# A change to a kernel

A Trainium2 kernel in raw Bass. Each change is traced through the code before it is run; then its result is given, and at the end why.

## The inputs

From the reference program:

~~~python
kernel_name = 'mk_seq_postln_d1_jaxref_r4_b4b142'
~~~

The reference program's inputs, by name, type and shape:

~~~text
L0_attn_x: float32 [1, 4096, 256]
L0_attn_norm_w: float32 [2, 256]
L0_attn_in_proj_w: float32 [2, 1024, 256]
L0_attn_conv_w: float32 [2, 512, 4]
L0_attn_conv_b: float32 [2, 512]
L0_attn_x_proj_w: float32 [2, 48, 512]
L0_attn_dt_w: float32 [2, 512, 16]
L0_attn_dt_b: float32 [2, 512]
L0_attn_A_log: float32 [2, 512, 16]
L0_attn_Dp: float32 [2, 512]
L0_attn_out_w: float32 [2, 256, 512]
L0_ffn_choice_w: float32 [8, 256]
L0_ffn_w1: float32 [8, 256, 512]
L0_ffn_w2: float32 [8, 512, 256]
~~~

## The kernel

This version passes the check below. Parts that the changes do not touch are left out, as marked.

~~~python
from contextlib import ExitStack
import concourse.bass as bass
from concourse import mybir
F32 = mybir.dt.float32
BF16 = mybir.dt.bfloat16
U32 = mybir.dt.uint32
ALU = mybir.AluOpType
ACT = mybir.ActivationFunctionType
AXX = mybir.AxisListType.X
P = 128
T = 4096
D = 256
DK = D // P
E = 512
ET = E // P
N = 16
R = 16
TAPS = 4
# ... lines 19 to 21 left out
TC = 256
NC = T // TC
BT = 64
NB = TC // BT
TJ = TC // P
KV = BT + 64
HN = 8
NU = ET * NB
DBC = 96
# ... lines 31 to 37 stand in the diff
P_DTB = P_CB + ET
P_DP = P_DTB + ET
P_ALL = P_DP + ET
NX = 8
CAP = T * 2 // NX
F = 512
FK = F // P
TT = T // P
CG = CAP // P
GRP = 8
NG = TT // GRP
VALS = 5
# ... lines 50 to 53 left out
def take_waits(eng, waited):
    eng.sem_inc(waited, 1)
def load_exp_ln(nc, act):
    act.add_instruction(mybir.InstLoadActFuncSet(
        name=nc.get_next_instruction_name(), engine=mybir.EngineType.Activation, act_func_set_id=EXP_LN_SET))
def unit(u):
    return divmod(u, NB)
# ... lines 61 to 67 stand in the diff
    return JOBS * g + 5
# ... lines 69 to 75 stand in the diff
    with ExitStack() as ctx:
        def sb(name, shape, dt=F32):
            return ctx.enter_context(nc.sbuf_tensor(name, shape, dt))
        def ps(name, shape, dt=F32):
            return ctx.enter_context(nc.psum_tensor(name, shape, dt))
        def sem(name):
            return ctx.enter_context(nc.semaphore(name))
        c_dram = nc.dram_tensor("c_rows", [2, NB, N, BT], F32, kind="Internal").ap()
# ... lines 84 to 88 left out
        rate = sb("rate", [P, ET, N])
        ident = sb("ident", [P, P])
        tri = sb("tri", [BT, BT])
        zcol = sb("zcol", [P, NB * N])
# ... lines 93 to 95 left out
        xnT = [sb(f"xnT{q}", [P, DK, TC]) for q in range(2)]
        tmp1 = sb("tmp1", [P, ET * TC])
        t1 = tmp1[:, :].rearrange("p (e t) -> p e t", e=ET)
        tmp3 = sb("tmp3", [P, ET * (TC + TAPS - 1)])
        xb = tmp3[:, :].rearrange("p (e t) -> p e t", e=ET)
        t3 = tmp3[:, 0:ET * TC].rearrange("p (e t) -> p e t", e=ET)
        eps_col = sb("eps_col", [P, 1])
        one_col = sb("one_col", [P, 1])
        halo = sb("halo", [P, ET, TAPS - 1])
        xc = [sb(f"xc{q}", [P, ET, TC]) for q in range(2)]
        sz = [sb(f"sz{q}", [P, ET, TC]) for q in range(2)]
        dl = [sb(f"dl{q}", [P, ET, TC]) for q in range(2)]
        dbc = sb("dbc", [DBC, TC])
        mv = [[sb(f"mv{q}{b}", [KV, N, BT]) for b in range(NB)] for q in range(2)]
        ut = [[sb(f"ut{q}{b}", [KV, E]) for b in range(NB)] for q in range(2)]
        da = [sb(f"da{e}", [P, NB, N, BT]) for e in range(ET)]
        a0 = [sb(f"a0{e}", [P, NB, N]) for e in range(ET)]
        cb = sb("cb", [P, NB, N * BT])
        skip = sb("skip", [P, ET, P])
        wdiag = sb("wdiag", [P, ET, TAPS, P])
        junk = sb("junk", [P, TJ, D])
        first = sb("first", [P, ET, N])
        hlast = sb("hlast", [P, ET, N])
        y = [sb(f"y{q}", [P, ET, TC]) for q in range(2)]
        xo = sb("xo", [P, TJ, D])
        x_all = [da[e][:].rearrange("p b n t -> p (b n t)").rearrange("p (j d) -> p j d", d=D)
                 for e in range(2)]
        pv = [ps(f"pv{s}", [P, N, BT]) for s in range(2)]
        pp = [ps(f"pp{s}", [P, 2, TC]) for s in range(2)]
        flat = [t[:].rearrange("p e t -> p (e t)") for t in pp]
        pY = ps("pY", [P, 512])
        pD = ps("pD", [P, 512])
        s = {n: sem("s_" + n) for n in (
            "x_copied", "const_loaded", "x0_loaded0", "x0_loaded1", "squared", "ssq_done",
            "w_loaded", "sqrt_done", "rstd_done", "rate", "zeroed", "x_loaded", "xn_done",
            "halo_done", "proj_done", "proj_read",
            "xc_done", "exp_neg_done", "one_plus_done", "correction_done", "ln_done", "sum_done",
# ... lines 133 to 142 stand in the diff
                prologue(l)
                front(l * NC, 0, 0)
                main(l * NC, 0, 0)
                main(l * NC + 1, 1, 1)
                with eng.Fori(0, (NC - 2 - tail) // 2) as i:
                    for j in range(2):
                        main(l * NC + 2 * i + 2 + j, 2 + j, 2 * i + 2 + j)
                for c in range(NC - tail, NC):
                    main(l * NC + c, c, c)
                post(l * NC + NC - 1, NC - 1, NC - 1)
        AHEAD = {"own": 0, "front": 1, "pre": 2, "back": -1, "late": -2}
        def there(kind, c):
            return 0 <= c + AHEAD[kind] <= NC - 1
        def slots(items, g, c, cc):
            table = {}
            for slot, kind, f in items:
                if there(kind, c):
                    d = AHEAD[kind]
                    table.setdefault(slot, []).append(lambda f=f, d=d: f(g + d, c + d, cc + d))
            return table
        @block.sync
        def _(sp):
            sp.dma_start(ident[:], ins["ident"]).then_inc(s["const_loaded"], 16)
            sp.dma_start(tri[:], ins["tri"]).then_inc(s["const_loaded"], 16)
            for q in range(2):
                for b in range(NB):
                    sp.dma_start(mv[q][b][BT:KV, :, :], ins["carry"]).then_inc(s["const_loaded"], 16)
            sp.wait_ge(s["x0_loaded1"], 16)
            sp.dma_start(seq[0:2 * TC, :], ins["x"][0:2 * TC, :]).then_inc(s["x_copied"], 16)
            sp.wait_ge(s["x_copied"], 16)
            def load_x(g, c, cc):
                if c:
                    sp.wait_ge(s["proj_done"], job_xt(g - 1, c - 1) + 1)
                    take_waits(sp, s["waited_sp"])
                sp.dma_start(x_in[:], seq[bass.ds(g * TC, TC), :].rearrange(
                    "(j p) d -> p j d", p=P)).then_inc(s["x_loaded"], 16)
            def store_c(g, c, cc):
                q = c % 2
                sp.wait_ge(s["proj_read"], job_xp(g) + 1)
                take_waits(sp, s["waited_sp"])
                sp.dma_start(c_dram[q].rearrange("b n t -> n b t"),
                             dbc[C_ROW:C_ROW + N, :].rearrange("n (b t) -> n b t", b=NB)
                             ).then_inc(s["c_stored"], 16)
            def load_c(g, c, cc):
                q = c % 2
                sp.wait_ge(s["c_stored"], 16 * g + 16)
                take_waits(sp, s["waited_sp"])
                for b in range(NB):
                    if c:
                        sp.wait_ge(s["p_done"], NU * (g - 1) + (ET - 1) * NB + b + 1)
                        take_waits(sp, s["waited_sp"])
                    sp.dma_start(cb[:, b, :], c_dram[q, b].rearrange("n t -> (n t)")
                                 .partition_broadcast(P)).then_inc(cb_loaded[b], 16)
            def load_xo(g, c, cc):
                if c:
                    sp.wait_ge(s["xo_stored"], 16 * g)
                    take_waits(sp, s["waited_sp"])
                    sp.wait_ge(s["sq_done"], g)
                    take_waits(sp, s["waited_sp"])
                sp.dma_start(xo[:], seq[bass.ds(g * TC, TC), :].rearrange(
                    "(j p) d -> p j d", p=P)).then_inc(s["xo_loaded"], 16)
            def store_xo(g, c, cc):
                sp.wait_ge(s["xo_done"], g + 1)
                take_waits(sp, s["waited_sp"])
                sp.dma_start(seq[bass.ds((g + NC) * TC, TC), :].rearrange(
                    "(j p) d -> p j d", p=P), xo[:]).then_inc(s["xo_stored"], 16)
            def prologue(l):
                sp.wait_ge(s["xo_stored"], l * (16 * NC))
                take_waits(sp, s["waited_sp"])
                sp.wait_ge(s["sq_done"], l * NC)
                take_waits(sp, s["waited_sp"])
# ... lines 214 to 223 left out
            items = [("front", store_c),
# ... lines 225 to 228 left out
            def main(g, c, cc):
# ... lines 230 to 233 left out
            def front(g, c, cc):
# ... lines 235 to 238 left out
                sp.wait_ge(s["rest_copied"], 16)
                take_waits(sp, s["waited_sp"])
                load_x(g + 2, 2, 2)
            def post(g, c, cc):
                store_xo(g - 1, c - 1, cc - 1)
                load_xo(g, c, cc)
                store_xo(g, c, cc)
            layers(sp, prologue, front, main, post, tail=4)
            sp.wait_ge(s["xo_stored"], 16 * NC * NL)
# ... lines 248 to 250 left out
        def _(act):
# ... lines 252 to 258 left out
            def prologue(l):
                act.wait_ge(s["padded"], 2 * NB)
                act.wait_ge(s["ssq_done"], TT // 2 + 1)
                act.wait_ge(s["sq_done"], l * NC)
# ... lines 263 to 267 left out
                for e in range(ET):
                    act.activation(skip[:, e, :], ident[:], ACT.Copy,
                                   scale=prm[:, P_DP + e:P_DP + e + 1]).then_inc(s["skip_set"], 1)
                    for k in range(TAPS):
                        act.activation(wdiag[:, e, k, :], ident[:], ACT.Copy,
                                       scale=prm[:, P_CW + e * TAPS + k:P_CW + e * TAPS + k + 1]
                                       ).then_inc(s["skip_set"], 1)
# ... lines 275 to 277 left out
            def x_norm(g, c, cc):
# ... lines 279 to 283 left out
            def halo_front(g, c, cc):
                if c == 0:
                    act.wait_ge(s["zeroed"], 1)
                    act.activation(xb[:, :, 0:TAPS - 1], zcol[:, 0:ET * (TAPS - 1)].rearrange(
                        "p (e t) -> p e t", e=ET), ACT.Copy).then_inc(s["halo_done"], 1)
                else:
                    act.wait_ge(s["dl_done"], g)
                    act.wait_ge(s["halo_set"], g)
                    act.activation(xb[:, :, 0:TAPS - 1], halo[:], ACT.Copy).then_inc(s["halo_done"], 1)
            def xnT_scale(g, c, cc):
                q, j = c % 2, job_xt(g, c)
                slot = job_xt(0, c) % 2
                if c >= 2:
                    act.wait_ge(s["proj_done"], job_z(g - 2, c - 2, 1) + 1)
                act.wait_ge(s["proj_done"], j + 1)
# ... lines 299 to 301 left out
                i.then_inc(s["proj_read"], 1)
            def xb_copy(i):
                def f(g, c, cc):
                    slot = job_x(0, c, i) % 2
                    act.wait_ge(s["proj_done"], job_x(g, c, i) + 1)
                    act.activation(xb[:, 2 * i:2 * i + 2, TAPS - 1:TAPS - 1 + TC], pp[slot][:], ACT.Copy
                                   ).then_inc(s["proj_read"], 1)
                return f
            def z_silu(i):
                def f(g, c, cc):
                    q, slot = c % 2, job_z(0, c, i) % 2
                    if i == 0 and c >= 2:
                        act.wait_ge(s["gate_done"], ET * (g - 1))
                    act.wait_ge(s["proj_done"], job_z(g, c, i) + 1)
                    act.activation(sz[q][:, 2 * i:2 * i + 2, :], pp[slot][:], ACT.Silu
                                   ).then_inc(s["proj_read"], 1)
                return f
            def halo_keep(g, c, cc):
                act.wait_ge(s["proj_read"], job_x(g, c, 1) + 1)
                act.wait_ge(s["halo_done"], g + 1)
                act.activation(halo[:], xb[:, :, TC:TC + TAPS - 1], ACT.Copy).then_inc(s["halo_set"], 1)
            def conv_out(i):
                def f(g, c, cc):
                    slot = job_conv(0, c, i) % 2
                    act.wait_ge(s["proj_done"], job_conv(g, c, i) + 1)
                    for e in range(2):
                        et = 2 * i + e
                        o = act.activation(t1[:, et, :], pp[slot][:, e, :], ACT.Identity,
                                           bias=prm[:, P_CB + et:P_CB + et + 1])
                    o.then_inc(s["proj_read"], 1)
                return f
            def xc_silu(g, c, cc):
                q = c % 2
                act.wait_ge(s["proj_read"], job_conv(g, c, 1) + 1)
                if c >= 2:
                    act.wait_ge(s["skip_done"], ET * (g - 1))
                act.activation(xc[q][:], t1, ACT.Silu).then_inc(s["xc_done"], 1)
            def exp_ln(g, c, cc):
                load_exp_ln(nc, act)
            def dbc_copy(g, c, cc):
                act.wait_ge(s["proj_done"], job_xp(g) + 1)
                if c:
                    act.wait_ge(s["c_stored"], 16 * g)
                act.activation(dbc[:], flat[job_xp(0) % 2][0:DBC, 0:TC], ACT.Copy).then_inc(s["proj_read"], 1)
            def softplus_in(g, c, cc):
# ... lines 347 to 350 left out
                for i in range(2):
                    j = job_dt(0, i)
                    act.wait_ge(s["proj_done"], job_dt(g, i) + 1)
                    for e in range(2):
                        et = 2 * i + e
                        bias = prm[:, P_DTB + et:P_DTB + et + 1]
                        act.activation(t1[:, et, :], pp[j % 2][:, e, :], ACT.Abs, bias=bias)
                        last = act.activation(dl[q][:, et, :], pp[j % 2][:, e, :], ACT.Relu, bias=bias)
                    last.then_inc(s["proj_read"], 1)
                act.wait_ge(s["proj_read"], job_dt(g, 1) + 1)
# ... lines 361 to 363 left out
            def softplus_ln(g, c, cc):
# ... lines 365 to 367 left out
            def ut_copy(b):
                def f(g, c, cc):
                    q, j = c % 2, job_u(0, c, b)
                    if b == 0 and c >= 2:
                        act.wait_ge(s["v_done"], NU * (g - 1))
                    act.wait_ge(s["proj_done"], job_u(g, c, b) + 1)
                    rows = BT if (b == 0 and c == 0) else BT + N
                    act.activation(ut[q][b][0:rows, :], flat[j % 2][0:rows, :], ACT.Copy
                                   ).then_inc(s["proj_read"], 1)
                return f
            def exps(et, n0, n1):
                def f(g, c, cc):
                    q = c % 2
                    if n0 == 0:
                        act.wait_ge(s["dl_done"], g + 1)
                        if c:
                            act.wait_ge(s["nsum_done"], ET * (g - 1) + et + 1)
                    for n in range(n0, n1):
                        ins_ = act.activation(da[et][:, :, n, :], dl[q][:, et, :].rearrange(
                            "p (b t) -> p b t", b=NB), ACT.Exp, scale=rate[:, et, n:n + 1])
                    if n1 == N:
                        ins_.then_inc(s["exp_done"], 1)
                        act.wait_ge(s["exp_done"], ET * g + et + 1)
                        act.activation(a0[et][:], da[et][:, :, :, 0], ACT.Copy).then_inc(s["a0_copied"], 1)
                        act.wait_ge(s["a0_copied"], ET * g + et + 1)
                        act.activation(da[et][:, :, :, 0], zcol[:].rearrange("p (b n) -> p b n", b=NB),
                                       ACT.Copy).then_inc(s["a_done"], 1)
                return f
            def square(g, c, cc):
                act.wait_ge(s["xo_done"], g + 1)
                for j in range(TJ):
                    i = act.activation(junk[:, j, :], xo[:, j, :], ACT.Square,
# ... lines 400 to 418 stand in the diff
                     ("own", exp_ln),
# ... lines 420 to 449 stand in the diff
                        d = AHEAD[kind]
                        f(g + d, c + d, cc + d)
            def post(g, c, cc):
                square(g - 1, c - 1, cc - 1)
                square(g, c, cc)
            layers(act, prologue, front, main, post)
        @block.tensor
        def _(pe):
            pe.wait_ge(s["const_loaded"], CONSTS)
            pe.wait_ge(s["padded"], 2 * NB)
            def prologue(l):
                pe.wait_ge(s["w_loaded"], W_ALL * (l + 1))
                pe.wait_ge(s["zeroed"], 3 * l + 4)
                pe.wait_ge(s["skip_set"], ET * (1 + TAPS) * (l + 1))
            def ring(job, first):
                if first > 1:
                    pe.wait_ge(s["proj_read"], job - 1)
                return first % 2
            def x_transpose(g, c, cc):
                slot = ring(job_xt(g, c), job_xt(0, c) if c == 0 else 2 + job_xt(0, c) % 2)
                pe.wait_ge(s["xn_done"], g + 1)
                for k in range(DK):
                    for j in range(TJ):
                        i = pe.transpose(pp[slot][:, k, j * P:(j + 1) * P],
                                         x_in[:, j, k * P:(k + 1) * P], ident[:])
                i.then_inc(s["proj_done"], 1)
            def project(slot, q, m0):
                for e in range(2):
                    m = m0 + e * P
                    for k in range(DK):
                        mm = pe.matmul(pp[slot][:, e, :], w_in[:, k, m:m + P], xnT[q][:, k, :],
                                       start=(k == 0), stop=(k == DK - 1))
                mm.then_inc(s["proj_done"], 1)
            def x_part(i):
                def f(g, c, cc):
                    j = job_x(0, c, i)
                    slot = ring(job_x(g, c, i), j if c == 0 else 2 + j % 2)
                    if i == 0:
# ... lines 488 to 504 stand in the diff
                    slot = ring(job_z(g, c, i), job_z(0, c, i))
                    project(slot, c % 2, E + 2 * i * P)
                return f
            def x_proj(g, c, cc):
                q, slot = c % 2, ring(job_xp(g), job_xp(0))
                pe.wait_ge(s["xc_done"], g + 1)
                for e in range(ET):
                    mm = pe.matmul(flat[slot][0:DBC, 0:TC], w_xp[:, e, :], xc[q][:, e, :],
                                   start=(e == 0), stop=(e == ET - 1))
                mm.then_inc(s["proj_done"], 1)
            def dt_proj(g, c, cc):
                pe.wait_ge(s["proj_read"], job_xp(g) + 1)
                for i in range(2):
                    slot = ring(job_dt(g, i), job_dt(0, i))
                    for e in range(2):
                        m = (2 * i + e) * P
                        mm = pe.matmul(pp[slot][:, e, :], w_dt[:, m:m + P], dbc[:],
                                       start=True, stop=True)
                    mm.then_inc(s["proj_done"], 1)
            def b_transpose(g, c, cc):
                pe.wait_ge(s["proj_read"], job_xp(g) + 1)
                if c >= 3:
                    pe.wait_ge(s["xo_done"], g - 2)
                take_waits(pe, s["waited_pe"])
                for b in range(NB):
                    mm = pe.transpose(pD[0:BT, b * DBC:(b + 1) * DBC], dbc[:, b * BT:(b + 1) * BT],
                                      ident[0:DBC, 0:DBC])
                mm.then_inc(s["bT_done"], 1)
            def u_block(b):
                def f(g, c, cc):
                    q, slot = c % 2, ring(job_u(g, c, b), job_u(0, c, b))
                    if b == 0:
                        pe.wait_ge(s["u_done"], g + 1)
                    else:
                        pe.wait_ge(s["moving_done"], NB * g + b)
                    take_waits(pe, s["waited_pe"])
                    for e in range(ET):
                        mm = pe.transpose(flat[slot][0:BT, e * P:(e + 1) * P], t1[:, e, b * BT:(b + 1) * BT],
                                          ident[:])
                    if c or b:
                        from_q, from_b = (q, b - 1) if b else (1 - q, NB - 1)
                        pe.wait_ge(s["proj_read"], (job_u(g, c, b - 1) if b else job_u(g - 1, c - 1, NB - 1)) + 1)
                        mm = pe.matmul(flat[slot][BT:BT + N, :], mv[from_q][from_b][:, :, BT - 1],
                                       ut[from_q][from_b][:], start=True, stop=True)
                    mm.then_inc(s["proj_done"], 1)
                return f
            def v_unit(g, c, u):
                q = c % 2
                et, b = unit(u)
                if et == 0:
                    pe.wait_ge(s["proj_read"], job_u(g, c, b) + 1)
                    pe.wait_ge(s["moving_done"], NB * g + b + 1)
                for h in range(N // HN):
                    if c or u >= 2:
                        pe.wait_ge(s["scan_done"], 2 * NU * g + 2 * u - 3 + h)
# ... lines 560 to 580 stand in the diff
                    q = c % 2
                    if j == 0:
                        pe.wait_ge(s["gate_done"], ET * (g + 1))
                        if c == NC - 1:
                            pe.wait_ge(s["xo_done"], g)
                        else:
                            pe.wait_ge(s["moving_done"], NB * (g + (2 if c == NC - 2 else 3)))
                    for e in range(ET):
                        mm = pe.matmul(pD[:, j * D:(j + 1) * D], y[q][:, e, j * P:(j + 1) * P],
                                       w_out[:, e, :], start=(e == 0), stop=(e == ET - 1))
                    if j == TJ - 1:
# ... lines 592 to 631 stand in the diff
                    v_unit(g, c, u)
# ... lines 633 to 643 stand in the diff
        @block.vector
        def _(dve):
            dve.memset(eps_col[:], EPS)
            dve.memset(one_col[:], 1.0)
            dve.memset(zcol[:], 0.0).then_inc(s["zeroed"], 1)
            dve.wait_ge(s["x0_loaded1"], 16)
            dve.tensor_tensor(x_all[1], x_all[1], x_all[1], ALU.mult).then_inc(s["squared"], 1)
            dve.wait_ge(s["squared"], 1)
            dve.tensor_reduce(ssq[:, TT // 2:TT], x_all[1], AXX, ALU.add).then_inc(s["ssq_done"], 1)
            def prologue(l):
                dve.wait_ge(s["sqrt_done"], l + 1)
                dve.reciprocal(rstd[:], rstd[:]).then_inc(s["rstd_done"], 1)
                dve.wait_ge(s["padded"], 2 * NB)
# ... lines 657 to 661 left out
            def step_size(g, c, cc):
                q = c % 2
                dve.wait_ge(s["ln_done"], g + 1)
                dve.scalar_tensor_tensor(t3, t3, -1.0, t1, ALU.add, ALU.subtract
# ... lines 666 to 669 left out
            def step_input(g, c, cc):
# ... lines 671 to 673 left out
                if c:
                    dve.wait_ge(s["proj_done"], job_u(g - 1, c - 1, NB - 1) + 1)
                dve.scalar_tensor_tensor(t1, dl[q][:], -U_FLOOR, xc[q][:], ALU.min, ALU.mult
                                         ).then_inc(s["u_done"], 1)
            def moving(b):
                def f(g, c, cc):
                    q = c % 2
                    if b == 0:
                        dve.wait_ge(s["bT_done"], g + 1)
                        if c >= 2:
                            dve.wait_ge(s["v_done"], NU * (g - 1))
                    bT = pD[0:BT, b * DBC + B_ROW:b * DBC + B_ROW + N]
                    dve.tensor_tensor(mv[q][b][0:BT, :, :],
                                      tri[:].rearrange("p (o t) -> p o t", o=1).broadcast_to([BT, N, BT]),
                                      bT.rearrange("p (n o) -> p n o", o=1).broadcast_to([BT, N, BT]),
                                      ALU.mult).then_inc(s["moving_done"], 1)
                return f
            def scan_unit(g, c, u):
                et, b = unit(u)
                a = da[et][:, b, :, :].rearrange("p n t -> p (n t)")
                if b == 0:
                    dve.wait_ge(s["a_done"], ET * g + et + 1)
                    if c:
                        dve.wait_ge(s["h_done"], NU * (g - 1) + NB * (et + 1))
# ... lines 698 to 704 left out
                dve.tensor_tensor(v0, v0, first[:, et, :], ALU.add).then_inc(s["add_done"], 1)
# ... lines 706 to 708 left out
                for h in range(N // HN):
                    to = slice(h * half, (h + 1) * half)
                    dve.tensor_tensor_scan(a[:, to], a[:, to], v[:, to], 0.0,
                                           ALU.mult, ALU.add).then_inc(s["scan_done"], 1)
                dve.wait_ge(s["scan_done"], 2 * NU * g + 2 * u + 2)
                h_end = da[et][:, b, :, BT - 1]
                if b < NB - 1:
# ... lines 716 to 719 left out
            def gate(et):
                def f(g, c, cc):
                    q = c % 2
                    dve.wait_ge(s["nsum_done"], ET * g + et + 1)
                    dve.wait_ge(s["proj_read"], job_z(g, c, 1) + 1)
                    if et == 0 and c >= 2:
                        dve.wait_ge(s["out_done"], g - 1)
                    dve.tensor_tensor(y[q][:, et, :], pY[:, 0:TC], sz[q][:, et, :], ALU.mult
                                      ).then_inc(s["gate_done"], 1)
                return f
            def residual(g, c, cc):
                dve.wait_ge(s["out_done"], g + 1)
                dve.wait_ge(s["xo_loaded"], 16 * (g + 1))
                dve.tensor_tensor(xo[:], pD[:].rearrange("p (j d) -> p j d", j=TJ), xo[:], ALU.add
                                  ).then_inc(s["xo_done"], 1)
            def front(g, c, cc):
                step_size(g, c, cc)
                step_input(g, c, cc)
# ... lines 738 to 752 stand in the diff
                for u in range(NU):
                    for f in table.get(u, []):
                        f()
                    scan_unit(g, c, u)
            def post(g, c, cc):
                gate(2)(g, c, cc)
                residual(g - 1, c - 1, cc - 1)
                gate(3)(g, c, cc)
                residual(g, c, cc)
            layers(dve, prologue, front, main, post)
        @block.gpsimd
        def _(pool):
            for q in range(2):
                for b in range(NB):
                    pool.memset(ut[q][b][BT:KV, :], 0.0).then_inc(s["padded"], 1)
            pool.wait_ge(s["x_loaded"], 16)
            pool.wait_ge(s["x_copied"], 16)
            pool.dma_start(seq[2 * TC:T, :], ins["x"][2 * TC:T, :]).then_inc(s["rest_copied"], 16)
            def step_size(g, c, cc):
                q = c % 2
                pool.wait_ge(s["exp_neg_done"], g + 1)
                pool.tensor_tensor(dl[q][:], dl[q][:], t1, ALU.add).then_inc(s["sum_done"], 1)
            def times_c(g, c, u):
                et, b = unit(u)
                h = da[et][:, b, :, :].rearrange("p n t -> p (n t)")
                pool.wait_ge(s["h_done"], NU * g + u + 1)
# ... lines 779 to 798 stand in the diff
            return ctx.enter_context(nc.sbuf_tensor(name, shape, dt))
        def ps(name, shape, dt=F32):
            return ctx.enter_context(nc.psum_tensor(name, shape, dt))
        def sem(name):
            return ctx.enter_context(nc.semaphore("m_" + name))
        table = nc.dram_tensor("x1_table", [T, D], F32, kind="Internal").ap()
# ... lines 805 to 836 left out
        slot = sb("slot", [P, NX, TT], U32)
# ... lines 838 to 846 left out
        gate = sb("gate", [P, NX, CG])
# ... lines 848 to 857 left out
        pY = [ps(f"pY{i}", [P, 2, D]) for i in range(2)]
        pR = ps("pR", [P, 2, NX * TT])
        pN = ps("pN", [P, 512])
        names = (
# ... lines 862 to 865 left out
            "fin_in1", "out", "eps", "total_set", "waited_sp", "waited_pool")
        s = {n: sem(n) for n in names}
# ... lines 868 to 875 left out
        def _(sp):
# ... lines 877 to 898 left out
            with sp.Fori(1, NX // 2) as i:
                for q in range(2):
                    sp.wait_ge(s["y_ps"], CG // 2 * (2 * i + q - 1))
                    take_waits(sp, s["waited_sp"])
# ... lines 903 to 960 left out
        def _(pe):
            pe.wait_ge(s["const"], 16 * 8)
            for k in range(NG):
                pe.wait_ge(s["x1"], k + 1)
                def logits(n):
# ... lines 966 to 968 left out
                    for a in range(2):
                        t = (2 * n + a) % GRP
                        for c in range(DK):
                            mm = pe.matmul(pN[:, t * NX:(t + 1) * NX], xT[n % 2][:, a, c, :], w_ch[:, c, :],
                                           start=(c == 0), stop=(c == DK - 1))
                        mm.then_inc(s["logit_ps"], 1)
                for i in range(GRP // 2):
# ... lines 976 to 978 left out
                    for a in range(2):
                        for c in range(DK):
                            mm = pe.transpose(pX[n % 2][:, a, c, :], xa[k % 2][:, 2 * i + a, c * P:(c + 1) * P],
                                              ident[:])
                    mm.then_inc(s["xT_ps"], 1)
# ... lines 984 to 998 left out
            for e in range(NX):
                pe.wait_ge(s["hot"], e + 1)
                for t in range(TT):
                    mm = pe.matmul(pH[0][:, e * CG * VALS:(e + 1) * CG * VALS], hot_p[e % 2][:, t, :],
                                   hot_val[:, e * TT + t, :, :].rearrange("p g v -> p (g v)"),
                                   start=(t == 0), stop=(t == TT - 1))
                mm.then_inc(s["listed"], 1)
            def expert(e, q, i):
                for j in range(CG // 2):
# ... lines 1008 to 1013 left out
                    for c in range(DK):
                        for a in range(2):
                            flat = pX[j % 2][:].rearrange("p a k c -> p (a k c)")
                            mm = pe.transpose(flat[:, (2 * c + a) * P:(2 * c + a + 1) * P],
                                              xe[q][:, 2 * j + a, c * P:(c + 1) * P], ident[:])
                    mm.then_inc(s["xeT_ps"], 1)
                for h in range(2):
                    pe.wait_ge(s["xeT_sb"], e * (CG // 2) + 2 * (h + 1))
                    for f in range(FK):
# ... lines 1023 to 1025 left out
                        for c in range(DK):
                            mm = pe.matmul(pH[m % 2][:], w1[q][:, c, f * P:(f + 1) * P],
                                           xeT[:, c, h * 512:(h + 1) * 512],
                                           start=(c == 0), stop=(c == DK - 1))
                        mm.then_inc(s["h_ps"], 1)
                for j in range(CG // 2):
# ... lines 1032 to 1037 left out
                    for a in range(2):
                        g = 2 * j + a
                        for f in range(FK):
                            mm = pe.matmul(pY[j % 2][:, a, :], hT[:, f, g * P:(g + 1) * P], w2[q][:, f, :],
                                           start=(f == 0), stop=(f == FK - 1))
                    mm.then_inc(s["y_ps"], 1)
# ... lines 1044 to 1046 left out
        def _(dve):
# ... lines 1048 to 1069 left out
            for k in range(NG):
                q = k % 2
                dve.wait_ge(s[f"xin{q}"], 32 * (k // 2 + 1))
                dve.tensor_tensor(xa[q][:], xa[q][:], xb2[q][:], ALU.add).then_inc(s["add"], 1)
                dve.wait_ge(s["add"], k + 1)
# ... lines 1075 to 1089 left out
            with dve.Fori(0, ROUNDS) as i:
# ... lines 1091 to 1099 left out
                dve.tensor_reduce(cnt[:], reach[:], AXX, ALU.add).then_inc(s["cnt"], 1)
# ... lines 1101 to 1109 left out
            dve.tensor_reduce(cnt[:, 0, :], gt[:], AXX, ALU.add).then_inc(s["cnt"], 1)
# ... lines 1111 to 1122 left out
            dve.tensor_tensor(gt[:], gt[:], ge[:], ALU.add).then_inc(s["eq"], 1)
# ... lines 1124 to 1156 left out
            dve.tensor_tensor(gate[:], gate[:], lists[:, :, :, 4], ALU.add).then_inc(s["chosen"], 1)
# ... lines 1158 to 1195 left out
        def _(pool):
            pool.wait_ge(s["x1_kept"], 16 * NG)
            def gather(e, q):
                pool.wait_ge(s["chosen"], e + 2)
                pool.wait_ge(s["xeT_ps"], (e - 1) * (CG // 2))
                take_waits(pool, s["waited_pool"])
# ... lines 1202 to 1204 left out
            def scatter(e, q):
                pool.wait_ge(s["total_set"], 16)
                pool.wait_ge(s["added"], e * (16 * CG))
                for g in range(CG):
                    pool.wait_ge(s["gated"], e * CG + g + 1)
                    take_waits(pool, s["waited_pool"])
                    pool.indirect_dma_start(total, bass.IndirectOffsetOnAxis(
                        ap=token_e[q][:, g:g + 1], axis=0), oe[q][:, g, :], None,
                        compute_op=ALU.add).then_inc(s["added"], 16)
# ... lines 1214 to 1225 left out
def kernel(**inputs):
# ... lines 1227 to 1232 left out
    x_proj = a["L0_attn_x_proj_w"].transpose(0, 2, 1)
    w_xp = np.zeros((NL, E, DBC), np.float32)
    for to, part in ((0, 0), (B_ROW, R), (C_ROW, R + N)):
# ... lines 1236 to 1284 left out
~~~

## The check

Each version is built for the chip and then run in the instruction-level simulator with its race detector on. The run must end, and the outputs must be finite and agree with the reference within bounds. A version can fail by a data race, a semaphore race, a deadlock, NaN or inf, wrong values, a read of memory that it has not written, or a refusal by the build. The simulator fills memory that was never written with NaN and refuses most reads of bytes that still belong to an earlier tile. The race detector takes semaphore waits and drains, with what follows from them, as order. Queue order serves between TensorE's matmuls and transposes, except in the row-tile case below; on another engine it does not order a compute instruction's write after an earlier compute instruction's read, whatever the distance. It also counts as data races, when nothing orders them, two engines on one PSUM bank and 32-partition quadrant, reads included; two matmuls from different row tiles of one tiling mode into one bank and quadrant; and two Pool instructions in which different Q7 cores both read or both write the same 16 partitions, the cores being counted from each operand's start partition. A wait on an engine's compute instruction covers its earlier compute instructions. Most reads of SBUF or PSUM bytes last written under another tensor's name are refused, padding included.

## Change 1, to the kernel above

~~~diff
--- before.py
+++ after.py
@@ -31,7 +31,7 @@
 B_ROW, C_ROW = 32, 64
 U_FLOOR = 2.0 ** -80
 JOBS = 14
-SPLIT = (0, 3, 6, N // 2)
+LEFT = 4
 P_NORM = 0
 P_CW = P_NORM + DK
 P_CB = P_CW + ET * TAPS
@@ -61,7 +61,7 @@
 def job_xt(g, k):
     return JOBS * g - (0 if k == 0 else 2 if k == 1 else 6)
 def job_x(g, k, i):
-    return JOBS * g + i + (1 if k == 0 else -1)
+    return JOBS * g + (1 + i if k == 0 else i - 1 if k == 1 else (-4, -1)[i])
 def job_conv(g, k, i):
     return JOBS * g + i + (3 if k == 0 else 1)
 def job_xp(g):
@@ -69,7 +69,7 @@
 def job_dt(g, i):
     return JOBS * g + 6 + i
 def job_u(g, k, b):
-    return JOBS * g + b + (8 if k in (0, NC - 1) else 9)
+    return JOBS * g + (8 + b if k in (0, NC - 1) else (9, 11, 12, 14)[b])
 def job_z(g, c, i):
     return JOBS * g + i + (12 if c == NC - 1 else 17)
 def build_mamba(nc, ins, seq):
@@ -133,10 +133,10 @@
             "dl_done", "u_done", "bT_done", "moving_done", "c_stored", "exp_done", "a0_copied",
             "a_done", "v_done", "first_done", "add_done", "scan_done", "h_done", "p_done",
             "nsum_done", "gate_done", "out_done", "xo_loaded", "xo_done", "xo_stored", "sq_done",
-            "halo_set", "padded", "rest_copied", "skip_set", "waited_sp", "waited_pe", "waited_pool",
+            "halo_set", "padded", "rest_copied", "skip_set", "waited_sp", "waited_pe", "waited_pool", "quarters_added",
             "skip_done")}
         cb_loaded = [sem(f"cb_loaded{b}") for b in range(NB)]
-        halves_added = [sem(f"halves_added{b}") for b in range(NB)]
+        halves_added = [sem(f"halves_added{h}") for h in range(2)]
         block = ctx.enter_context(nc.Block())
         def layers(eng, prologue, front, main, post, tail=2):
             with eng.Fori(0, NL) as l:
@@ -400,19 +400,19 @@
                                        accum_out=ssq[:, bass.ds(cc * TJ + j, 1)])
                 i.then_inc(s["sq_done"], 1)
             def conv_in(g, c, cc):
-                for f in (x_norm, xnT_scale, halo_front, xb_copy(0), xb_copy(1), halo_keep, conv_out(0),
-                          conv_out(1)):
+                for f in (x_norm, xnT_scale, halo_front, xb_copy(0), xb_copy(1), halo_keep, conv_out(0)):
                     f(g, c, cc)
             def front(g, c, cc):
                 conv_in(g, c, cc)
-                for f in (xc_silu, exp_ln, dbc_copy, softplus_in, softplus_ln):
+                for f in (conv_out(1), xc_silu, exp_ln, dbc_copy, softplus_in, softplus_ln):
                     f(g, c, cc)
                 for b in range(NB):
                     exps(0, b * (N // NB), (b + 1) * (N // NB))(g, c, cc)
                     ut_copy(b)(g, c, cc)
                 conv_in(g + 1, 1, 1)
                 exps(1, 0, N)(g, c, cc)
-            items = [("own", exps(2, 0, 8)),
+            items = [("front", conv_out(1)),
+                     ("own", exps(2, 0, 8)),
                      ("own", z_silu(0)),
                      ("own", z_silu(1)),
                      ("front", xc_silu),
@@ -420,30 +420,28 @@
                      ("own", exps(2, 8, N)),
                      ("pre", x_norm),
                      ("front", dbc_copy),
-                     ("own", exps(3, 0, 4)),
                      ("front", softplus_in),
                      ("late", square),
+                     ("own", exps(3, 0, 4)),
+                     ("front", softplus_ln),
                      ("own", exps(3, 4, 8)),
-                     ("front", softplus_ln),
+                     ("pre", xnT_scale),
                      ("own", exps(3, 8, N)),
-                     ("pre", xnT_scale),
                      ("front", exps(0, 0, 4)),
                      ("front", ut_copy(0)),
+                     ("pre", halo_front),
+                     ("pre", xb_copy(0)),
                      ("front", exps(0, 4, 8)),
                      ("front", ut_copy(1)),
                      ("front", exps(0, 8, 12)),
                      ("front", ut_copy(2)),
+                     ("pre", xb_copy(1)),
+                     ("pre", halo_keep),
                      ("front", exps(0, 12, N)),
                      ("front", ut_copy(3)),
-                     ("front", exps(1, 0, 4)),
-                     ("pre", halo_front),
-                     ("pre", xb_copy(0)),
-                     ("pre", xb_copy(1)),
-                     ("pre", halo_keep),
-                     ("front", exps(1, 4, 8)),
+                     ("front", exps(1, 0, 8)),
                      ("pre", conv_out(0)),
-                     ("front", exps(1, 8, N)),
-                     ("pre", conv_out(1))]
+                     ("front", exps(1, 8, N))]
             def main(g, c, cc):
                 for kind, f in items:
                     if there(kind, c):
@@ -488,17 +486,19 @@
                         pe.wait_ge(s["proj_read"], job_xt(g, c) + 1)
                     project(slot, c % 2, 2 * i * P)
                 return f
-            def conv(i):
-                def f(g, c, cc):
-                    slot = ring(job_conv(g, c, i), job_conv(0, c, i))
-                    pe.wait_ge(s["halo_done"], g + 1)
-                    pe.wait_ge(s["proj_read"], job_x(g, c, i) + 1)
-                    for e in range(2):
-                        et = 2 * i + e
-                        for k in range(TAPS):
-                            mm = pe.matmul(pp[slot][:, e, :], wdiag[:, et, k, :], xb[:, et, k:k + TC],
-                                           start=(k == 0), stop=(k == TAPS - 1))
-                    mm.then_inc(s["proj_done"], 1)
+            def conv(et):
+                def f(g, c, cc):
+                    i, e = divmod(et, 2)
+                    slot = job_conv(0, c, i) % 2
+                    if e == 0:
+                        ring(job_conv(g, c, i), job_conv(0, c, i))
+                        pe.wait_ge(s["halo_done"], g + 1)
+                        pe.wait_ge(s["proj_read"], job_x(g, c, i) + 1)
+                    for k in range(TAPS):
+                        mm = pe.matmul(pp[slot][:, e, :], wdiag[:, et, k, :], xb[:, et, k:k + TC],
+                                       start=(k == 0), stop=(k == TAPS - 1))
+                    if e == 1:
+                        mm.then_inc(s["proj_done"], 1)
                 return f
             def z_part(i):
                 def f(g, c, cc):
@@ -560,21 +560,20 @@
                     mm = pe.matmul(pv[u % 2][:, h * HN:(h + 1) * HN, :], ut[q][b][:, et * P:(et + 1) * P],
                                    mv[q][b][:, h * HN:(h + 1) * HN, :], start=True, stop=True)
                 mm.then_inc(s["v_done"], 1)
-            def n_sum(et, part):
-                def f(g, c, cc):
-                    if part == 0:
-                        if c or et:
-                            pe.wait_ge(s["gate_done"], ET * g + et)
-                        for b in range(NB):
-                            pe.wait_ge(halves_added[b], 16 * (ET * g + et + 1))
-                        take_waits(pe, s["waited_pe"])
-                        pe.matmul(pY[:, 0:TC], skip[:, et, :], xc[c % 2][:, et, :], start=True, stop=False
-                                  ).then_inc(s["skip_done"], 1)
-                    for n in range(SPLIT[part], SPLIT[part + 1]):
+            def skip_term(et):
+                def f(g, c, cc):
+                    if c or et:
+                        pe.wait_ge(s["gate_done"], ET * g + et)
+                    pe.matmul(pY[:, 0:TC], skip[:, et, :], xc[c % 2][:, et, :], start=True, stop=False
+                              ).then_inc(s["skip_done"], 1)
+                return f
+            def n_sum(et):
+                def f(g, c, cc):
+                    pe.wait_ge(s["quarters_added"], 16 * (ET * g + et + 1))
+                    for n in range(LEFT):
                         mm = pe.matmul(pY[:, 0:TC], ident[:], da[et][:, :, n, :], start=False,
-                                       stop=(n == SPLIT[3] - 1))
-                    if part == 2:
-                        mm.then_inc(s["nsum_done"], 1)
+                                       stop=(n == LEFT - 1))
+                    mm.then_inc(s["nsum_done"], 1)
                 return f
             def out_proj(j):
                 def f(g, c, cc):
@@ -592,40 +591,39 @@
                         mm.then_inc(s["out_done"], 1)
                 return f
             def front(g, c, cc):
-                for f in (x_transpose, x_part(0), x_part(1), conv(0), conv(1), x_proj, dt_proj, b_transpose):
+                for f in (x_transpose, x_part(0), x_part(1), conv(0), conv(1), conv(2), conv(3), x_proj, dt_proj,
+                          b_transpose):
                     f(g, c, cc)
                 for b in range(NB):
                     u_block(b)(g, c, cc)
-                for f in (x_transpose, x_part(0), x_part(1), conv(0), conv(1)):
+                for f in (x_transpose, x_part(0), x_part(1), conv(0), conv(1), conv(2)):
                     f(g + 1, 1, 1)
-            items = [(0, "back", n_sum(2, 2)),
-                     (0, "own", z_part(0)),
-                     (1, "own", z_part(1)),
-                     (2, "back", n_sum(3, 0)),
-                     (2, "late", out_proj(0)),
-                     (3, "back", n_sum(3, 1)),
-                     (3, "late", out_proj(1)),
-                     (4, "back", n_sum(3, 2)),
-                     (4, "front", x_proj),
-                     (5, "front", dt_proj),
-                     (6, "own", n_sum(0, 0)),
-                     (6, "front", b_transpose),
-                     (7, "own", n_sum(0, 1)),
-                     (7, "pre", x_transpose),
-                     (8, "own", n_sum(0, 2)),
-                     (9, "front", u_block(0)),
-                     (10, "own", n_sum(1, 0)),
-                     (10, "front", u_block(1)),
-                     (11, "own", n_sum(1, 1)),
-                     (11, "front", u_block(2)),
-                     (12, "own", n_sum(1, 2)),
-                     (12, "front", u_block(3)),
-                     (13, "pre", x_part(0)),
-                     (14, "own", n_sum(2, 0)),
-                     (13, "pre", x_part(1)),
+            items = [(0, "front", conv(3)),
+                     (1, "back", skip_term(2)),
+                     (1, "back", n_sum(2)),
+                     (2, "own", z_part(0)),
+                     (2, "back", skip_term(3)),
+                     (3, "own", z_part(1)),
+                     (4, "late", out_proj(0)),
+                     (5, "late", out_proj(1)),
+                     (5, "front", x_proj),
+                     (6, "front", dt_proj),
+                     (7, "back", n_sum(3)),
+                     (7, "front", b_transpose),
+                     (8, "pre", x_transpose),
+                     (9, "own", skip_term(0)),
+                     (9, "own", n_sum(0)),
+                     (10, "front", u_block(0)),
+                     (10, "pre", x_part(0)),
+                     (11, "front", u_block(1)),
+                     (12, "front", u_block(2)),
+                     (12, "pre", x_part(1)),
+                     (13, "front", u_block(3)),
+                     (13, "own", skip_term(1)),
+                     (13, "own", n_sum(1)),
                      (14, "pre", conv(0)),
-                     (15, "own", n_sum(2, 1)),
-                     (15, "pre", conv(1))]
+                     (15, "pre", conv(1)),
+                     (15, "pre", conv(2))]
             def main(g, c, cc):
                 table = slots(items, g, c, cc)
                 for u in range(NU):
@@ -633,11 +631,12 @@
                     for f in table.get(u, []):
                         f()
             def post(g, c, cc):
-                n_sum(2, 2)(g, c, cc)
+                skip_term(2)(g, c, cc)
+                n_sum(2)(g, c, cc)
                 for j in range(TJ):
                     out_proj(j)(g - 1, c - 1, cc - 1)
-                for part in range(3):
-                    n_sum(3, part)(g, c, cc)
+                skip_term(3)(g, c, cc)
+                n_sum(3)(g, c, cc)
                 for j in range(TJ):
                     out_proj(j)(g, c, cc)
             layers(pe, prologue, front, main, post)
@@ -738,15 +737,15 @@
                 for b in range(NB):
                     moving(b)(g, c, cc)
             items = [(1, "back", gate(2)),
-                     (4, "late", residual),
-                     (5, "back", gate(3)),
-                     (6, "front", moving(0)),
-                     (7, "front", step_size),
-                     (8, "front", step_input),
+                     (5, "late", residual),
+                     (7, "back", gate(3)),
+                     (7, "front", moving(0)),
+                     (8, "front", step_size),
+                     (9, "front", step_input),
                      (9, "own", gate(0)),
-                     (9, "front", moving(1)),
-                     (10, "front", moving(2)),
-                     (11, "front", moving(3)),
+                     (10, "front", moving(1)),
+                     (11, "front", moving(2)),
+                     (12, "front", moving(3)),
                      (13, "own", gate(1))]
             def main(g, c, cc):
                 table = slots(items, g, c, cc)
@@ -779,20 +778,40 @@
                 if et == 0:
                     pool.wait_ge(cb_loaded[b], 16 * (g + 1))
                 pool.tensor_tensor(h, h, cb[:, b, :], ALU.mult).then_inc(s["p_done"], 1)
+                if b % 2 == 0:
+                    return
+                h2 = b // 2
                 pool.wait_ge(s["p_done"], NU * g + u + 1)
                 if c or et:
-                    pool.wait_ge(halves_added[b], 16 * (ET * g + et))
+                    pool.wait_ge(halves_added[h2], 16 * (ET * g + et))
                 take_waits(pool, s["waited_pool"])
-                pool.dma_start(da[et][:, b, 0:N // 2, :], da[et][:, b, N // 2:N, :], accum_op=ALU.add
-                               ).then_inc(halves_added[b], 16)
-            items = [(6, "front", step_size)]
+                to = da[et][:, b - 1:b + 1, :, :]
+                pool.dma_start(to[:, :, 0:N // 2, :], to[:, :, N // 2:N, :], accum_op=ALU.add
+                               ).then_inc(halves_added[h2], 16)
+            def add_quarters(et):
+                def f(g, c, cc):
+                    for h2 in range(2):
+                        pool.wait_ge(halves_added[h2], 16 * (ET * g + et + 1))
+                    if c or et:
+                        pool.wait_ge(s["quarters_added"], 16 * (ET * g + et))
+                    take_waits(pool, s["waited_pool"])
+                    pool.dma_start(da[et][:, :, 0:N // 4, :], da[et][:, :, N // 4:N // 2, :], accum_op=ALU.add
+                                   ).then_inc(s["quarters_added"], 16)
+                return f
+            items = [(2, "back", add_quarters(3)),
+                     (6, "own", add_quarters(0)),
+                     (7, "front", step_size),
+                     (10, "own", add_quarters(1)),
+                     (14, "own", add_quarters(2))]
             def main(g, c, cc):
                 table = slots(items, g, c, cc)
                 for u in range(NU):
                     for f in table.get(u, []):
                         f()
                     times_c(g, c, u)
-            layers(pool, lambda l: None, step_size, main, lambda g, c, cc: None)
+            def post(g, c, cc):
+                add_quarters(3)(g, c, cc)
+            layers(pool, lambda l: None, step_size, main, post)
 def build_experts(nc, ins, x0, x2, out):
     with ExitStack() as ctx:
         def sb(name, shape, dt=F32):
~~~

### Trace

1. Hunks in order.
 - `SPLIT` becomes `LEFT = 4`.
 - `job_x` and `job_u` are renumbered (ring slots of pp0/pp1).
 - Semaphore `quarters_added` is new; `halves_added` shrinks from NB=4 to 2.
 - ACT: `conv_out(1)` moves from "pre" to first in the next iteration; the items are reordered.
 - PE: conv is split per et; `n_sum` becomes `skip_term` plus a four-matmul `n_sum`; the slots are moved.
 - DVE: items are shifted by one.
 - Pool: one halving DMA per two blocks, a quarter DMA per et, and a new post.

2. Job numbering, steady c (2..14), base 14g. For chunk g: xt −6, x0 −4, x1 −1, conv 1 and 2, xp 5 (`return JOBS * g + 5`), dt 6,7, u 9,11,12,14, z 17,18. PE issue order in main(g), with front=g+1 and pre=g+2, relative to 14g:
 - slot 0: conv(3) of g+1, job 16.
 - z 17,18; xp 19; dt 20,21; xt(g+2)=22.
 - u0=23, x0(g+2)=24, u1=25, u2=26, x1(g+2)=27, u3=28.
 - conv0/1 of g+2 = 29, and conv(2) opens job 30.
 The run 16..30 is contiguous, and the next main starts by finishing 14(g+1)+16=30.

3. Edge chunks. Front c=0: xt 0, x 1,2, conv 3,4, xp 5, dt 6,7, u 8..11. Then chunk 1: xt = 14−2 = 12, x = 13,14, conv 15,16.
 main(0): finish 16, z 17,18, xp 19, dt 20,21, xt(2)=28−6=22, u0(1)=23, x0(2)=24, u 25,26, x1(2)=27, u3=28, conv 29,30. Contiguous.
 main(14): front=15, "pre" absent: conv(3) 16, z 17,18, xp 19, dt 20,21, then u(15)=14·15+8..11 = 14g+22..25, contiguous.
 main(15): z = +12,13, i.e. 14·15+12, following u3 at +11. The next layer starts at 14·16 = 15·14+14. All consistent.

4. ACT order of `proj_read` increments. main(g): conv_out(1) of g+1 (16), z 17,18, dbc_copy 19, softplus_in 20,21, xnT_scale 22, ut0 23, xb_copy(0) 24, ut1 25, ut2 26, xb_copy(1) 27, ut3 28, conv_out(0) 29. This matches jobs. xc_silu waits `proj_read` ≥ job_conv(1)+1 = 17, given by its own conv_out(1). halo_keep waits for job_x(1)+1 = 28, after xb_copy(1). At the front, conv_in for chunk 1 ends with job 15, then main(0) starts with job 16.

5. Ring: does each PE job wait for the same slot's previous read? `pe.wait_ge(s["proj_read"], job - 1)` means job−2 was read. Slot parity: 14 is even, so local parity suffices. x_part uses `2 + j % 2`; with j = −4,−1 this gives 0 and 1. job_x(g) parity: −4 even, slot 0; −1 odd, slot 1. In conv, `slot = job_conv(0,c,i) % 2` with ring on the opening half. conv(3) in the next main writes the other column half of the same job with no new ring; nothing between uses that slot, since job 31 opens after job 30 ends. ACT meanwhile reads job 29 in the other pp tensor. Does conv(2) share a bank? pp is 512 fp32, one bank, and e=0 and e=1 are both PE. Does e=1 with start clear bits of e=0? It only clears, and the e=0 group is finished.

6. `u_block` for b≥1 reads `ut` of b−1 after `proj_read` ≥ job_u(b−1)+1. job_u(g,c,0) with c=1: 14+9=23, where from is job_u(g−1,0,3)=11, so wait 12. For c=15: from job_u(g−1,14,3)=14·14+14. v_unit also waits job_u+1.
 v_unit(0..3) of the next main wait job_u(b)+1, all read by ACT at the end of its items before the next main. PE at u=0 of the next main has conv(3) after v_unit(0). No inversion.

7. xb lifetime. xb shares tmp3 with t3, which step_size uses. ACT pre order: halo_front waits `dl_done` ≥ g(pre), meaning dl of g+1 is done; it comes before xb_copy. xb_copy(0) of g+2 follows halo_front. But conv(3) of g+1, now at main(g) slot 0, reads xb of g+1, while t3 is written by ACT softplus_in, after dt_proj on PE. `proj_read`≥17 needs proj_done of job 16, so conv reads are complete by then, as conv_out(1) waits `job_conv(g,c,1)+1`. Closed for ACT writes. halo_keep's read of xb is earlier on ACT, and softplus writes t3 later on ACT, after xc_silu's wait on `proj_read` from ACT's own conv_out(1), which is later than halo_keep and so covers it; halo_front of the next chunk waits `halo_set`. softplus_in's lines 347-350 are left out; what they wait on is not shown. DVE's t3 write waits ln_done, later than those.

8. t1 lifetime. conv_out(0) of g+2 writes t1[:,0:2] at the end of main(g), while u_block(3) of g+1 reads t1. conv_out(0) waits proj_done for job 29+1, past u3's job 28. conv_out(1) writes later still. Pool's step_size reads t1 before sum_done. DVE step_size reads t1 and then step_input overwrites it. xc_silu reads t1 on ACT before softplus_in's writes, whose waits `proj_done` of dt depend on x_proj, which waits `xc_done`. Closed.

9. PE order versus DVE and ACT for deadlock. conv(0) in slot 14 waits proj_read of x0; conv(2) waits x1's read (28), given by ACT before exps(0,12). ut3 needs u3, issued in slot 13 before. ACT's x0 copy waits halo_front, which needs dl_done: DVE step_size at slot 8. DVE step_size waits `ln_done`, ACT softplus_ln, needing Pool sum_done, Pool slot 7 before times_c(7). times_c(6) needs h_done unit 6, DVE unit 6 precedes DVE slot 8. ACT before softplus_ln: exps(3,0,4) needs `nsum_done` of et 3 of g−1: ET(g−1)+4. PE n_sum(3) back is at slot 7, after v_unit(7). v_unit(7) waits scan_done 2·7−3+h = up to 12 units, i.e. unit 5. DVE unit 5 needs a_done et 1, done. n_sum(3) waits quarters_added; Pool back quarter is before times_c(2). Is n_sum(3) after dt_proj: dt waits dbc_copy, on ACT before exps(3,0,4). DVE gate(3) at slot 7 before scan_unit(7) waits n_sum(3), issued after v_unit(7); v_unit(7) needs only unit 5 scans. Good. softplus_in waits dt at slot 6. square("late") waits xo_done of g−2+1: DVE residual slot 5, out_proj slot 5 after v_unit(5).

10. out_proj late (g−2) at PE slot 4 and 5 waits gate_done ET(g−1): gate 3 of g−2, done in main(g−1) slot 7. Also moving_done NB·(g−2+3)=NB(g+1): moving of g, made in main(g−1). Is pD free? residual(g−2) must precede b_transpose(g+1) at slot 7, which waits xo_done ≥ (g+1)−2 = g−1. Residual at DVE slot 5 gives it. Good. DVE residual at 5 needs out_proj(1) after v_unit(5), which needs unit 3 scans.

11. scan_unit(8), et 2, needs a_done et 2 from ACT exps(2,8,N), which precedes dbc_copy. exps(2) waits nsum_done ET(g−1)+3: n_sum(2) back at PE slot 1 after v_unit(1), needing skip_term(2): gate_done ET(g−1)+2, gate(1) at DVE slot 13 previous. Quarter 2 from Pool slot 14 previous. But conv_out(1) precedes on ACT: conv(3) slot 0. Fine. DVE gate(2) slot 1 waits `nsum_done` back 3 and proj_read job_z. skip_term(3) at slot 2 waits gate(2), DVE slot 1. z at PE 2,3; ring for 17 needs job 15 read, 18 needs job 16 read. Fine.

12. Does the halving DMA race? `to = da[et][:, b-1:b+1]` reads n 8..15 and adds into 0..7. Which waits cover block b−1? `p_done` ≥ NU·g+u+1 covers both. Quarter DMA for et waits both `halves_added` at 16(ET·g+et+1). Each halves semaphore has the previous increment waited before the next issue: threshold 16(ET·g+et). add_quarters(0) sits at Pool slot 6, before times_c(6); the DMAs for et 0 were issued at u=1,3. add_quarters(1) at 10 after u=7; (2) at 14 after u=11; (3) at next 2 after 15. Previous halves for units (et,b=3) all precede. Is h2 wait at u=5 (et 1) for halves of et 0 satisfied? Yes, they are in flight.

13. Does da get rewritten early? exps(et) waits `nsum_done`; n_sum waits quarters, which implies halves. For cb: load_c reuses cb[b] after p_done of last et. h_end and DVE reads of da precede h_done. Pool times_c multiplies after h_done. PE n_sum reads n 0..3, `LEFT` = N/4. 16→8→4 is right. n_sum's AP da[:, :, n, :] is 4×64 = 256, matching pY[:,0:TC].

14. The xc read by skip_term. xc_silu for c≥2 waits skip_done ≥ ET(g−1), all four skips of g−2. skip_term(3) of g−2 ran in main(g−1) slot 2. xc_silu of front g+1 waits ET·g: skips of g−1, whose et 3 is at main(g) slot 2. ACT xc_silu follows z_silu, and x_proj is at PE slot 5, after it. skip_term waited before on Pool DMAs but here `gate_done` only; pY is still held from skip to n_sum. skip_term(3) opens pY with start at slot 2 and n_sum(3) at slot 7: no other pY write between. Does dropping the Pool waits lose an xc dependency? skip needs xc_done, and PE waited that in x_proj of the same chunk. `skip` weights come from prologue.

15. x_part(i) i==1: xnT wait only at i==0, same engine. xnT_scale for c≥2 waits z(g−2,1) done; pre g+2 thus z of g, done. x_norm for g+2 writes x_in while x_transpose is later; load_x waits job_xt(g−1) done. load lines unchanged. For c=1: job_xt(1)=12; load_x of c=2 waits 13. Fine.

16. PE ring deadlock around u blocks: x0 (24) at slot 10 after u0 needs proj_read 23 (job 22 xnT) and waits job_xt+1. u1 (25) needs job 23 read: ACT ut_copy(0), after exps(0,0,4). That needs nsum_done of et 0 of g, since front exps(0) waits ET·g+1: PE n_sum(0) slot 9 precedes. Pool add_quarters(0) slot 6. ut_copy(0) waits v_done NU·g for chunk g−1, done. exps(0) also waits dl_done. exps(1,0,8) waits nsum ET·g+2: PE slot 13 n_sum(1), Pool slot 10; Pool slot 10 waits only DMAs. conv_out(0) waits conv(1), PE slot 15, ring 29 needs job 27 read; v_unit(15) waits unit 13. DVE 13 has gate(1), needing n_sum(1) in PE slot 13 after v_unit(13), which needs unit 11; u_block(3) precedes in slot 13, waiting moving(3) at DVE slot 12, fine. skip_term(1) waits gate(0): DVE slot 9 waits n_sum(0) at PE slot 9 after v_unit(9) only. u_block(0) at PE 10 waits u_done, DVE 9, and v_unit(10) unit 8. u2 waits moving(2) at 11. Closed.

17. moving(0) at DVE 7 waits bT_done, PE slot 7, after n_sum(3). `gate(3)` precedes. pD bank: moving reads against out_proj writes; out_proj next waits moving_done NB(g+1). For the layer end c=NC−2: NB(g+2); c=15 waits xo_done g. Post order: PE skip(2), n_sum(2), out(14), skip(3), n_sum(3), out(15); DVE gate(2), residual, gate(3), residual; Pool post adds quarters(3). Matches. skip(3) waits gate(2). c=15, main(15) late = 13.

18. Layer change. Pool `add_quarters(3)` in post uses c=15, then c=0, et=0 of layer 2 skips the previous-halves waits. With `if c or et`, at c=0 et=0 in layer 1 the new halving DMA increments after 16·64, but add_quarters(3) of post waited halves to 16(ET·g+4) on Pool, so ordered. The quarters semaphore: add_quarters(0) at c=0 skips its wait on the last quarters(3) increment. Pool reaches it only after p_done waits on layer-2 units, which require DVE scans, a_done, ACT and prologue. The prologue waits `sq_done`, after xo_done of the last chunk, after gate(3), nsum, and quarters. Also PE's n_sum wait precedes that. Ordered transitively.
 Front of Pool in layer 2, step_size, likewise waits exp_neg_done.

19. Weighing. Issue order, ring slots and each moved wait agree at first, middle and last chunks. Riskiest is the quarter DMA over both halving DMAs, closed by the two `halves_added` waits. The second risk is conv(3) reading xb across the main boundary, closed by proj_done of job 16. Forecast: the version passes, with some residual doubt over left-out lines such as those at 347-350.

Verdict before the run: it passes the check (chance of passing: 80 in 100).

### Result

The version failed with a data race.

~~~text
PsumBankConflict: PSUM bank conflict (core 0): PE WRITE(pp1) and the earlier Activation READ(pp1) both use PSUM bank 5, partitions 0-31, and nothing orders them: the earlier instruction is Activation instruction #190 and engine PE is only synchronized with Activation instructions through #189.
Prior Instruction I-1008 : ACT Activation wait:S[s_proj_done]>=R[Activation_tmp_953] out=[dt.float32@tmp3_set+521:[[1036, 128], [259, 2], [1, 256]]] in=[dt.float32@pp1_set:[[512, 128], [1, 512]], 0, 1, 0] func=ActivationFunctionType.Copy  update:S[s_proj_read]++1
Current Instruction I-2458 :  PE Matmult wait:S[s_proj_read]>=R[PE_tmp_2455] out=[dt.float32@pp1_set:[[512, 128], [1, 256]]] in=[dt.float32@tmp3_set:[[1036, 128], [1, 256]], dt.float32@wdiag_set:[[2048, 128], [1, 128]]] start_tensor_calc=True stop_tensor_calc=False tile_size=(128, 128) tile_position=(0, 0) 
~~~

## Trying a fix

The matmul writes the first half of `pp1` from `tmp3` at offset 0 with `wdiag` entry 0, so it is `conv(0)`. ACT #190 copies `pp1` to `tmp3` offset 521 = 2·259+3, so it is `xb_copy(1)`. Take x1 of g+2 as job 27 and `conv(0)` as job 29, both in slot 1. `ring` waits only if `first > 1`, but `job_conv(0, c, 0)` is 1 for c>0, so no ring wait is made. The remaining wait, `job_x(g, c, 0) + 1`, now reaches only job 24. Before the change x0 was the slot's previous job, -1, and that wait sufficed; `(-4, -1)[i]` in `job_x` set off the fault. Steps 5 and 16 assumed the ring wait. The repair must wait for `job - 1` = 28 reads. Passing `2 + slot` does so, as `x_part` does, and keeps the order. The other printed `ring` calls need no change.

~~~diff
--- before.py
+++ after.py
@@ -492,5 +492,5 @@
                     slot = job_conv(0, c, i) % 2
                     if e == 0:
-                        ring(job_conv(g, c, i), job_conv(0, c, i))
+                        ring(job_conv(g, c, i), 2 + slot)
                         pe.wait_ge(s["halo_done"], g + 1)
                         pe.wait_ge(s["proj_read"], job_x(g, c, i) + 1)
~~~

`conv(0)` now waits for 28 reads, which include `xb_copy(1)` of job 27. No cycle arises: that copy needs x1, issued at PE slot 12, and ACT makes it before `ut_copy(3)`. `conv(2)` already waited for job 28, and chunk 0 already had its ring waits. The wait is only an added one, so the remaining risk is a second fault in the moved quarter additions or at the layer change, hidden by this early stop. Chance of passing: 84 in 100.

The patched version passed the check.

The pass confirms that the uncovered read of x1 was the fault, and shows no second one behind it in the quarter additions or at the layer change; the patched version was not run on a chip. The patch cures the fault. In chunk 1 the new wait equals the explicit one, `proj_read` ≥ 14g, so it adds no order there. Nothing of the change is given up.

## Why change 1 failed

A job in a two-slot ring may write only after job−2 has been read, and `ring` waits for that only under `if first > 1`. Before the change, the explicit wait for x0 supplied the same count, `proj_read` ≥ 14g for c ≥ 1, by coincidence. Now that wait asks for 14g−3 from chunk 2 on, and u_block(3)'s ring wait raises it only to 14g−1.

A chip would be exposed too (not run): the Trainium skill's PSUM page says a TensorE write and a ScalarE access on one bank and quadrant collide, unarbitrated, and the matmul could overwrite x1 before its copy.

The trace in hindsight. Step 5 failed. It took "`pe.wait_ge(s["proj_read"], job - 1)` means job−2 was read" as true for every job and accepted "ring on the opening half" without evaluating the guard.

Step 16 repeated the error: "ring 29 needs job 27 read". Job 29 itself asks only for 25 reads, and u_block(3) brings that to 27, one short of the 28 that job 27's read needs.

Step 2 had already listed 27 as x1 and 29 as conv, so setting those beside the guard would have shown the gap. Step 19's "ring slots and each moved wait agree" falls with them.

Step 16 also misnames two waits, without bearing on the failure: `u_block(b)` for b ≥ 1 waits `moving_done` ≥ NB·g + b, so u2 needs only moving(1), at DVE slot 10, and u3 only moving(2), at slot 11. The real waits are weaker than the ones the step checked, so its finding of no deadlock there stands, and the patched version ran to its end. Two smaller slips bear on nothing either. Step 1 says that the DVE items are shifted by one, but `gate(3)` moves from slot 5 to 7, and `gate(2)`, `gate(0)` and `gate(1)` stay. Step 9 writes "up to 12 units" where the count is 12 scan halves, that is six units, which does end at unit 5.

To carry over. When jobs in a two-slot ring are renumbered, evaluate the ring helper's own guard for each caller. Where it skips the wait, check that the other waits, beside it or earlier on the same engine, still reach the read of the job that now last used that slot.
